# A change to a kernel

A Trainium2 kernel in raw Bass for eight cores. Each change is traced through the code before it is run; then its result is given, and at the end why.

## The inputs

From the reference program:

~~~python
kernel_name = 'mk_prb_d1_jaxref_2048_6486e7'
def setup_inputs(seed: int = 0):
    np.random.seed(seed)
    _w = jnp.asarray
    def _L0_attn_setup():
        import jax, jax.numpy as jnp
        import numpy as np
        D_MODEL = 2048
        NUM_HEADS = 16
        NUM_GROUPS = 4
        HEAD_DIM = D_MODEL // NUM_HEADS
        ROPE_THETA = 10000.0
        def apply_rope(x):
            B, S, H, Dh = x.shape
            inv_freq = 1.0 / ROPE_THETA ** (jnp.arange(0, Dh, 2, dtype=jnp.float32) / Dh)
            pos = jnp.arange(S, dtype=jnp.float32)
            ang = pos[:, None] * inv_freq[None, :]
            cos = jnp.cos(ang)[None, :, None, :]
            sin = jnp.sin(ang)[None, :, None, :]
            x1 = x[..., 0::2]
            x2 = x[..., 1::2]
            r1 = x1 * cos - x2 * sin
            r2 = x1 * sin + x2 * cos
            return jnp.stack([r1, r2], axis=-1).reshape(B, S, H, Dh)
        key = jax.random.key(seed)
        kx, kq, kk, kv, ko = jax.random.split(key, 5)
        B, S = (4, 4096)
        x = jax.random.normal(kx, (B, S, D_MODEL), dtype=jnp.float32)
        init = 0.02
        Wq = jax.random.normal(kq, (D_MODEL, D_MODEL), dtype=jnp.float32) * init
        Wk = jax.random.normal(kk, (D_MODEL, D_MODEL), dtype=jnp.float32) * init
        Wv = jax.random.normal(kv, (D_MODEL, D_MODEL), dtype=jnp.float32) * init
        Wo = jax.random.normal(ko, (D_MODEL, D_MODEL), dtype=jnp.float32) * init
        return {'x': x, 'Wq': Wq, 'Wk': Wk, 'Wv': Wv, 'Wo': Wo}
    _L0_attn_in = _L0_attn_setup()
    def _L0_ffn_setup():
        import jax, jax.numpy as jnp
        import numpy as np
        DIM = 2048
        HID = 5632
        ZERO_POINT = 128.0
        def _qlinear(x, wq, scale):
            W = (wq.astype(jnp.float32) - ZERO_POINT) * scale[:, None]
            return jnp.einsum('bsd,hd->bsh', x, W)
        key = jax.random.key(seed)
        ks = jax.random.split(key, 7)
        B, S = (4, 2048)
        sg = jax.random.uniform(ks[1], (HID,)) * (0.02 / np.sqrt(DIM)) + 0.0001
        su = jax.random.uniform(ks[3], (HID,)) * (0.02 / np.sqrt(DIM)) + 0.0001
        sd = jax.random.uniform(ks[5], (DIM,)) * (0.02 / np.sqrt(HID)) + 0.0001
        return {'x': jax.random.normal(ks[0], (B, S, DIM), dtype=jnp.float32), 'wq_gate': jax.random.randint(ks[2], (HID, DIM), 0, 256, dtype=jnp.int32), 's_gate': sg, 'wq_up': jax.random.randint(ks[4], (HID, DIM), 0, 256, dtype=jnp.int32), 's_up': su, 'wq_down': jax.random.randint(ks[6], (DIM, HID), 0, 256, dtype=jnp.int32), 's_down': sd}
    _L0_ffn_in = _L0_ffn_setup()
    _d = {
        "L0_attn_x": _L0_attn_in["x"],
        "L0_attn_Wq": _L0_attn_in["Wq"],
        "L0_attn_Wk": _L0_attn_in["Wk"],
        "L0_attn_Wv": _L0_attn_in["Wv"],
        "L0_attn_Wo": _L0_attn_in["Wo"],
        "L0_ffn_wq_gate": _L0_ffn_in["wq_gate"],
        "L0_ffn_s_gate": _L0_ffn_in["s_gate"],
        "L0_ffn_wq_up": _L0_ffn_in["wq_up"],
        "L0_ffn_s_up": _L0_ffn_in["s_up"],
        "L0_ffn_wq_down": _L0_ffn_in["wq_down"],
        "L0_ffn_s_down": _L0_ffn_in["s_down"],
    }
    _x0 = _d["L0_attn_x"]
    _d["L0_attn_x"] = jax.random.normal(jax.random.fold_in(jax.random.key(seed), 1), (2, 8192, 2048), dtype=_x0.dtype)
    del _x0
    return _d
~~~

## The kernel

This version passes the check below. Parts that the changes do not touch are left out, as marked.

~~~python
import numpy as np
import contextlib
import ml_dtypes
import concourse.bass as bass
import concourse.mybir as mybir
from concourse.bass_utils import run_bass_kernel_spmd
F32 = mybir.dt.float32
BF16 = mybir.dt.bfloat16
U8 = mybir.dt.uint8
AF = mybir.ActivationFunctionType
ALU = mybir.AluOpType
AX = mybir.AxisListType
# ... lines 13 to 17 left out
NCH = 2
NGRP = CH // 8
NBAT = NGRP // 4
# ... lines 21 to 24 left out
KB = 1024
# ... lines 26 to 28 left out
AHEAD = 4
X1A, X2B, DAB, S1, SA, SB, S2 = range(7)
D1, D7, D2, D5, D6 = range(5)
class Unit:
    def __init__(self, kind, c, u, i, nj):
        self.kind = kind
# ... lines 35 to 45 left out
        un = Unit(kind, c, len(units), n[kind], nj)
# ... lines 47 to 69 left out
def build_program():
# ... lines 71 to 75 left out
    dwo = nc.dram_tensor("wo", [8, 128, 4096], BF16, kind="ExternalInput").ap()
# ... lines 77 to 90 left out
    def at(name, shape, dt, o):
        k = names[name] = names.get(name, 0) + 1
        return nc.alloc_sbuf_tensor_at(f"{name}_{k}", shape, dt, offset=BASE + o)
    X7 = at("X7", [128, 7 * 4096], BF16, 0)
    Qb = at("Qb", [128, 16384], BF16, 56 * KB)
    Vb = at("Vb", [128, 16384], BF16, 88 * KB)
    Kb = at("Kb", [128, 16384], BF16, 120 * KB)
    xbuf = [at("xbuf", [128, 2048], F32, o * KB) for o in (56, 64, 72, 80, 120, 128, 136, 144)]
    xn_b = [at("xn_b", [128, 2048], BF16, (88 + 4 * k) * KB) for k in range(4)]
    TX = at("TX", [128, 8192], BF16, 104 * KB)
    xpre = at("xpre", [128, 2048], F32, 188 * KB)
    xpre_n = at("xpre_n", [128, 2048], BF16, 188 * KB)
    xn_l = [at("xn_l", [128, 2048], BF16, o * KB) for o in (24, 28, 32, 36, 140, 144, 148, 16)]
    attn = [at("attn", [128, 8192], BF16, (120 + 16 * k) * KB) for k in range(2)]
# ... lines 105 to 112 stand in the diff
        "fz": [at("raw", [128, 6144], BF16, o * KB) for o in (140, 167)],
    }
    DF = {
        "all": [at("wdf", [128, 5120], BF16, o * KB) for o in (160, 178)],
# ... lines 117 to 123 stand in the diff
           (at("sta", [128, 2048], F32, 188 * KB), 0, 1024, 512)]
    G = at("gate", [128, 2048], BF16, 188 * KB)
    ST = [at("st", [128, 2048], F32, o * KB) for o in (0, 8)]
# ... lines 127 to 133 stand in the diff
        t = at(name, shape, dt, m)
        m += nbytes
        return t
    eye_f = ata("eye_f", [128, 128], F32, 512)
    eye_b = ata("eye_b", [128, 128], BF16, 256)
# ... lines 139 to 151 left out
    ri4 = ata("ri4", [128, 12], F32, 48)
    assert BASE + m <= 229376 - 512, f"sbuf over budget: {BASE + m}"
    pq = nc.alloc_psum_tensor("pq", [128, 2048], F32)
    p3 = pq[:, 1536:2048]
    pb4 = nc.alloc_psum_tensor("pb4", [128, 1024], BF16)
    pb5 = nc.alloc_psum_tensor("pb5", [128, 1024], BF16)
    pb6 = nc.alloc_psum_tensor("pb6", [128, 1024], BF16)
    pb7 = nc.alloc_psum_tensor("pb7", [128, 1024], BF16)
    BA = [pq[:, 0:512], pb4[:].bitcast(F32)]
    BB = [pq[:, 512:1024], pb5[:].bitcast(F32)]
    BC = [pq[:, 1024:1536], pb6[:].bitcast(F32)]
    BF = [p3, p3]
# ... lines 164 to 171 stand in the diff
    s_eye = sem("s_eye")
    s_scl = sem("s_scl")
# ... lines 174 to 203 left out
    v_c = sem("v_c")
    a_qe = sem("a_qe")
# ... lines 206 to 211 left out
    p_tp = sem("p_tp")
    v_y = sem("v_y")
# ... lines 214 to 227 stand in the diff
    PER = len(UNITS) // NCH
    GU0 = 24
    WO0 = GU0 + 2 * AHEAD
    EF0 = WO0 + 8
    FA0 = EF0 + 2 * (GP[0] - AHEAD)
    FZ0 = PER - 8
    EIGHT = list(range(GU0, WO0)) + list(range(EF0, PER))
    TILES = (0, 4, 1, 5, 2, 6, 3, 7)
    BLOCKS = [(b % 2) * 16 + b // 2 for b in range(NBAT)]
    def stage(un):
        return un.kind if un.kind in ("fa", "fz") else "all"
    def raw_of(un):
        return RAW[stage(un)][un.u % 2]
    def df_of(un):
        return DF[stage(un)][un.u % 2]
    def banks(un):
        return 1 if GU0 <= un.u - un.c * PER < WO0 else un.u % 2
    def before(un):
        for v in range(un.u - 1, -1, -1):
# ... lines 247 to 255 stand in the diff
        return t[:, o:o + 512]
    def parts(place):
        t, first, far, near = place
        return view(t, first, [[far, 2], [near, 2], [1, 512]])
    def loads(un):
        k = un.u - un.c * PER
        if un.ct < 0:
            return un.c * 16 + (k // 2 + 1 if k < GU0 else GU0 // 2 + (k - WO0) // 2 + 1)
        return un.c * len(EIGHT) // 2 + EIGHT.index(k) // 2 + 1
    def view(t, off, dims):
        row = t[:].ap[0][0]
        return bass.AP(t, off, [[row, 128]] + dims)
    def operand(un, name, j):
        if un.kind in ("qkv", "gate", "up"):
# ... lines 270 to 279 stand in the diff
            return 7 * j + name
        if j < AHEAD:
            return 4 * j + name if name < SA else 16 + 3 * j + name - SA
# ... lines 283 to 295 left out
    def diff(un, k, j):
        o = (k * un.nj + j) * 128
        return df_of(un)[:, o:o + 128]
    def qkv_dst(un, b, tb):
        ob = 2 * un.pr + b
        slot = PERM[ob] if un.mat == 0 else ob
        return DST[un.mat][:].rearrange("p (g s i) -> p g s i", s=NH, i=8)[:, tb * 64:(tb + 1) * 64, slot, :]
    def by8(ap):
        return ap.rearrange("p (g i) -> p g i", i=8)
    def issue_x(e, k, half):
        rows = TILES[k] * 128 + 64 * half
        e.dma_start(xbuf[k][64 * half:64 * half + 64, :], dx[rows:rows + 64, :]).then_inc(s_x[k], 16)
    def sync_program(e):
# ... lines 309 to 326 left out
        def store_ahead(i):
            e.wait_ge(a_pn, i + 1)
# ... lines 329 to 334 stand in the diff
                e.wait_ge(v_c, 6 * un.u + 6)
                e.dma_start(scr_parts(un), parts(STW[0])).then_inc(s_do[0], 16)
            else:
                e.wait_ge(a_we, 2 * un.i + 2)
                e.wait_ge(v_c, 6 * un.u + 6)
                e.dma_start(scr_parts(un), parts(STW[1])).then_inc(s_do[1], 16)
        def load_last(un):
# ... lines 342 to 347 left out
            else:
                e.wait_ge(p_prod, 7 * (un.c * PER + FZ0))
# ... lines 350 to 362 left out
        for c in range(NCH):
            base = c * PER
            if c == 0:
                for k in range(8):
                    issue_x(e, k, 0)
                load_raw(UNITS[base])
                load_raw(UNITS[base + 1])
                load_ahead(0)
            for k in range(2, GU0):
                load_raw(UNITS[base + k])
                if c == 0 and k % 2 == 1 and k < 18:
# ... lines 374 to 379 stand in the diff
                if k + 2 < 8:
                    load_raw(UNITS[base + WO0 + k + 2])
                store_partial(UNITS[base + WO0 + k])
            load_last(UNITS[base + FZ0])
            load_last(UNITS[base + FZ0 + 1])
# ... lines 385 to 405 left out
    def gpsimd_program(e):
# ... lines 407 to 412 left out
        def load_raw(un):
            u = un.u
            k = u - un.c * PER
            if k in (FA0, FA0 + 1):
                e.wait_ge(p_prod, 7 * (un.c * PER + EF0))
# ... lines 418 to 420 left out
            elif k == FZ0:
                e.wait_ge(p_prod, 7 * (un.c * PER + FA0 + 8))
# ... lines 423 to 428 left out
            elif un.kind == "up":
                src = dwu[GOFF[un.g] + un.j]
# ... lines 431 to 451 stand in the diff
            if un.g == 0 and un.op == 0:
                e.wait_ge(s_do[0], 16 * 4 * (un.c + 1))
                e.wait_ge(s_do[1], 16 * 4 * (un.c + 1))
            e.dma_start(scr_parts(un), parts(STA[k]), accum_op=ALU.add).then_inc(s_acc[k], 16)
        for c in range(NCH):
            base = c * PER
            load_raw(UNITS[base + EIGHT[0]])
# ... lines 459 to 473 stand in the diff
        def wait_b(w):
            if w.kind == "qkv":
                e.wait_ge(a_qe, 2 * w.i + 1)
            elif w.kind == "wo":
# ... lines 478 to 486 left out
        def wait_c(w):
            if w.kind == "qkv":
                e.wait_ge(a_qe, 2 * w.i + 2)
# ... lines 490 to 493 left out
            elif w.kind == "up":
                e.wait_ge(v_a, 4 * w.i + 2)
            elif w.kind == "fa":
                e.wait_ge(a_f, 4 * w.i + 2)
# ... lines 498 to 503 stand in the diff
                ins = e.matmul(bank[banks(un)], weights(un, k, j), operand(un, name, j),
                               start=(first and j == 0), stop=(j == un.nj - 1), skip_group_check=True)
            ins.then_inc(p_prod, 1)
        def unit(un):
# ... lines 508 to 523 stand in the diff
                wait_b(w)
            if un.ct >= 0:
                e.wait_ge(a_ct, un.ct + 1)
# ... lines 527 to 532 stand in the diff
                e.wait_ge(v_xs, 5 * un.c + 2)
# ... lines 534 to 541 stand in the diff
                    e.wait_ge(v_y, 2 * w.i + 1)
            if k == 0:
# ... lines 544 to 551 stand in the diff
            if un.kind == "fz" and un.op > 0:
# ... lines 553 to 579 stand in the diff
                last = UNITS[c * PER + 15]
                e.wait_ge(a_qe, 2 * last.i + 2)
                e.wait_ge(v_c, 6 * last.u + 6)
# ... lines 583 to 586 left out
            for j in range(4):
                g = b * 4 + j
# ... lines 589 to 595 stand in the diff
                e.wait_ge(a_qe, 2 * last.i + 2)
# ... lines 597 to 626 stand in the diff
            e.wait_ge(v_f, 4 * un.i + 4)
            for h, bank, tiles in ((0, BAh[s], (2, 1)), (1, pb7[:], (0, 3))):
                if h == 1:
                    e.wait_ge(v_y, 2 * un.i)
                for j in range(4):
                    for b in range(2):
                        o = tiles[b] * 512 + j * 128
                        ins = e.transpose(bank[:, j * 256 + b * 128:j * 256 + (b + 1) * 128], ot[:, o:o + 128], eye_b[:])
                ins.then_inc(p_tp, 1)
        e.wait_ge(v_const, 4)
        for c in range(NCH):
            for i in range(8):
                n = 8 * c + i
                for h in range(2):
# ... lines 641 to 651 left out
                    elif c > 0:
                        e.wait_ge(v_y, 16 * c - 2)
                        if i == 1 and h == 1:
                            e.wait_ge(v_c, 6 * PER * c)
                    src = xn_b[n % 4] if c == 0 else xn_l[i]
                    for j in range(8):
                        kc = h * 8 + j
                        ins = e.transpose(pb[:, j * 128:(j + 1) * 128], src[:, kc * 128:(kc + 1) * 128], eye_b[:])
# ... lines 660 to 674 left out
    def vector_program(e):
        def diffs(un):
# ... lines 677 to 683 left out
            if k < 2:
                e.wait_ge(p_prod, 7 * PER * un.c)
# ... lines 686 to 691 left out
            e.tensor_tensor(view(df, 0, [[n, 3], [1, n]]), view(raw, 0, [[n, 3], [1, n]]),
                            view(raw, 3 * n, [[0, 3], [1, n]]), ALU.subtract).then_inc(v_df, 1)
            e.tensor_tensor(view(df, 3 * n, [[n, 2], [1, n]]), view(raw, n, [[n, 2], [1, n]]),
                            view(raw, 0, [[0, 2], [1, n]]), ALU.subtract).then_inc(v_df, 1)
        def unit(un):
# ... lines 697 to 717 stand in the diff
                e.wait_ge(s_scr[un.op % 2], 16 * (i // 2 + 1))
                ot, st = OT[un.op % 2], ST[un.op % 2]
# ... lines 720 to 723 left out
            e.tensor_tensor(s4[:], s4[:], BB[s], ALU.subtract).then_inc(v_c, 1)
            h0, h1 = 2 * (GOFF[un.g] + un.j), 2 * (GOFF[un.g] + un.j) + 1
            o0, o1 = 2 * un.op, 2 * un.op + 1
            if un.kind == "up":
                e.wait_ge(a_g, 4 * i + 4)
                if un.g == 0 and un.j < AHEAD:
                    e.wait_ge(p_av, NBAT * un.c + 6 * un.j + 4)
                if un.g == 0 and un.j == AHEAD:
                    e.wait_ge(s_do[1], 16 * 4 * (un.c + 1))
                e.scalar_tensor_tensor(act(un, SB, un.j), BB[s], suT[:, h0:h0 + 1], G[:, 0:512],
                                       ALU.mult, ALU.mult).then_inc(v_a, 1)
# ... lines 735 to 742 stand in the diff
                if un.g == 0 and un.j < AHEAD:
                    e.wait_ge(p_av, NBAT * un.c + 6 * un.j + 6)
                e.scalar_tensor_tensor(act(un, S2, un.j), BC[s], suT[:, h1:h1 + 1], G[:, 512:1024],
                                       ALU.mult, ALU.mult).then_inc(v_a, 1)
# ... lines 747 to 754 stand in the diff
            e.wait_ge(v_c, 6 * u + 3)
            if un.kind == "qkv":
                e.tensor_tensor(qkv_dst(un, 0, 0), by8(s4[:]), by8(BA[s]), ALU.add).then_inc(v_c, 1)
            elif un.kind == "wo":
                e.tensor_tensor(part(STW[un.op % 2], 2), s4[:], BA[s], ALU.add).then_inc(v_c, 1)
            else:
                e.tensor_tensor(s4[:], s4[:], BA[s], ALU.add).then_inc(v_c, 1)
            if un.kind == "up":
                e.wait_ge(v_c, 6 * u + 5)
                e.scalar_tensor_tensor(act(un, X1A, un.j), s4[:], suT[:, h0:h0 + 1], G[:, 1024:1536],
                                       ALU.mult, ALU.mult).then_inc(v_a, 1)
            if un.kind == "fz":
                e.wait_ge(v_c, 6 * u + 5)
                e.scalar_tensor_tensor(ot[:, 1024:1536], s4[:], sdT[:, o0:o0 + 1], st[:, 1024:1536],
# ... lines 769 to 776 stand in the diff
                e.tensor_tensor(qkv_dst(un, 1, 1), by8(s1[:]), by8(BF[s]), ALU.add).then_inc(v_c, 1)
            elif un.kind == "wo":
                e.tensor_tensor(part(STW[un.op % 2], 3), s1[:], BF[s], ALU.add).then_inc(v_c, 1)
            else:
                e.tensor_tensor(s1[:], s1[:], BF[s], ALU.add).then_inc(v_c, 1)
            if un.kind == "up":
                e.wait_ge(v_c, 6 * u + 6)
                e.scalar_tensor_tensor(act(un, X2B, un.j), s1[:], suT[:, h1:h1 + 1], G[:, 1536:2048],
                                       ALU.mult, ALU.mult).then_inc(v_a, 1)
                e.wait_ge(v_a, 4 * i + 4)
                if un.g == 0 and un.j < AHEAD:
                    e.wait_ge(p_av, NBAT * un.c + 8 * un.j + 7)
                e.tensor_tensor(act_pair(un, S1, SA, un.j), act_pair(un, SB, S2, un.j),
                                act_twice(un, X1A, un.j), ALU.add).then_inc(v_as, 1)
                e.wait_ge(v_as, 3 * i + 1)
                e.tensor_tensor(act_pair(un, SB, S2, un.j), act_pair(un, SB, S2, un.j),
                                act_twice(un, X2B, un.j), ALU.add).then_inc(v_as, 1)
                e.tensor_tensor(act(un, DAB, un.j), act(un, X1A, un.j), act(un, X2B, un.j),
                                ALU.subtract).then_inc(v_as, 1)
            if un.kind == "fz":
# ... lines 797 to 817 stand in the diff
            e.wait_ge(p_tp, 2 * un.i + 1)
            e.tensor_tensor(XR[k][:, 0:1024], BAh[s], XR[k][:, 0:1024], ALU.add).then_inc(v_y, 1)
            e.wait_ge(p_tp, 2 * un.i + 2)
            e.tensor_tensor(XR[k][:, 1024:2048], pb7[:], XR[k][:, 1024:2048], ALU.add).then_inc(v_y, 1)
        def stats_ahead(i):
# ... lines 823 to 825 left out
            for j in range(4):
                ins = e.bn_stats(bn6[:, 24 * sl + 6 * j:24 * sl + 6 * j + 6], xpre[:, 512 * j:512 * (j + 1)])
            ins.then_inc(v_bn, 1)
# ... lines 829 to 832 left out
        def scale_ahead(i):
# ... lines 834 to 836 left out
            e.reciprocal(rstd[:, sl:sl + 1], stdt[:, sl:sl + 1]).then_inc(v_rc, 1)
            e.wait_ge(v_rc, n + 1)
            e.tensor_scalar(nmr[:, sl:sl + 1], mv2[:, 2 * sl:2 * sl + 1], rstd[:, sl:sl + 1], -1.0,
                            ALU.mult, ALU.mult).then_inc(v_nmr, 1)
# ... lines 841 to 843 left out
        for c in range(NCH):
            def stats(i):
# ... lines 846 to 850 left out
                for j in range(4):
                    ins = e.bn_stats(bn6[:, 24 * sl + 6 * j:24 * sl + 6 * j + 6], xbuf[n][:, 512 * j:512 * (j + 1)])
# ... lines 853 to 875 left out
            def x_sum(name):
                x1a, x2b = X7[:, X1A * 4096:(X1A + 1) * 4096], X7[:, X2B * 4096:(X2B + 1) * 4096]
                x1b, x2a = TX[:, 0:4096], TX[:, 4096:8192]
# ... lines 879 to 885 left out
                elif name == SA:
                    e.tensor_tensor(dst, x1a, x2a, ALU.add).then_inc(v_xs, 1)
                elif name == DAB:
                    if c > 0:
                        e.wait_ge(p_tp, 16 * c)
                    e.tensor_tensor(dst, x1a, x2b, ALU.subtract).then_inc(v_xs, 1)
                elif name == S2:
                    if c > 0:
                        e.wait_ge(s_y[1], 32 * 4 * c)
                    e.tensor_tensor(dst, x2a, x2b, ALU.add).then_inc(v_xs, 1)
                else:
                    e.tensor_tensor(dst, x1a, x1b, ALU.add).then_inc(v_xs, 1)
# ... lines 898 to 905 left out
            else:
                for i in range(8):
# ... lines 908 to 910 left out
                    if i == 5:
                        diffs(UNITS[c * PER])
            x_sum(SB)
            x_sum(SA)
            x_sum(DAB)
            x_sum(S2)
            x_sum(S1)
# ... lines 918 to 924 stand in the diff
            if c + 1 == NCH:
                add_rows(UNITS[(c + 1) * PER - 1])
    def scalar_program(e):
# ... lines 928 to 954 left out
                e.wait_ge(v_c, 6 * w.u + 6)
        def unit(un):
# ... lines 957 to 963 stand in the diff
                n = 8 + k // 2
# ... lines 965 to 967 left out
            e.wait_ge(p_prod, 7 * u + 1)
# ... lines 969 to 988 stand in the diff
                e.activation(xpre_n[:], xpre[:], AF.Identity, bias=nmr[:, sl:sl + 1],
                             scale=rstd[:, sl:sl + 1]).then_inc(a_pn, 1)
            if un.kind == "qkv":
                e.wait_ge(v_c, 6 * u + 3)
                e.activation(qkv_dst(un, 0, 1), by8(BB[s]), AF.Copy).then_inc(a_qe, 1)
# ... lines 994 to 996 left out
                e.activation(qkv_dst(un, 1, 0), by8(BC[s]), AF.Copy).then_inc(a_qe, 1)
# ... lines 998 to 1000 left out
            if un.kind == "wo":
                st = STW[un.op % 2]
                if un.op >= 2 or un.c > 0:
                    e.wait_ge(s_do[un.op % 2], 16 * (i // 2))
                e.wait_ge(v_c, 6 * u + 3)
# ... lines 1006 to 1018 stand in the diff
                    e.wait_ge(v_a, 4 * i)
                if un.g == 0 and un.j == AHEAD:
                    e.wait_ge(s_do[0], 16 * 4 * (un.c + 1))
                if un.g == 1 and un.j == 0:
# ... lines 1023 to 1040 stand in the diff
                o0, o1 = 2 * un.op, 2 * un.op + 1
                st = STA[un.op % 2]
# ... lines 1043 to 1045 left out
                e.activation(part(st, 0), BB[s], AF.Copy, scale=sdT[:, o0:o0 + 1]).then_inc(a_f, 1)
                e.wait_ge(v_c, 6 * u + 4)
                e.activation(part(st, 1), BC[s], AF.Copy, scale=sdT[:, o1:o1 + 1]).then_inc(a_f, 1)
# ... lines 1049 to 1051 left out
                e.activation(part(st, 2), s4[:], AF.Copy, scale=sdT[:, o0:o0 + 1]).then_inc(a_f, 1)
                e.wait_ge(v_c, 6 * u + 6)
                e.activation(part(st, 3), s1[:], AF.Copy, scale=sdT[:, o1:o1 + 1]).then_inc(a_f, 1)
        def exponentials(c, b):
# ... lines 1056 to 1074 stand in the diff
                    issue_x(e, i, 1)
                e.wait_ge(v_const, 3)
            def evict_xnt(i):
# ... lines 1078 to 1086 left out
                e.activation(dst, PBQ[(2 * i) % 4].rearrange("p (k t) -> p k t", t=128), AF.Copy).then_inc(a_xnt, 1)
            if c == 0:
                for i in range(8):
# ... lines 1090 to 1096 left out
                    for h in range(2):
                        e.activation(xn_b[sl][:, h * 1024:(h + 1) * 1024], xbuf[n][:, h * 1024:(h + 1) * 1024], AF.Identity,
                                     bias=nmr[:, sl:sl + 1], scale=rstd[:, sl:sl + 1]).then_inc(a_xn, 1)
# ... lines 1100 to 1135 left out
def kernel(L0_attn_x, L0_attn_Wq, L0_attn_Wk, L0_attn_Wv, L0_attn_Wo,
# ... lines 1137 to 1139 left out
    wq, wk, wv, wo, wg, wu, wd = _prep_weights(
# ... lines 1141 to 1167 left out
~~~

## The check

Each version is built for the chip and then run in the instruction-level simulator with its race detector on. The run must end, and the outputs must be finite and agree with the reference within bounds. A version can fail by a data race, a semaphore race, a deadlock, NaN or inf, wrong values, a read of memory that it has not written, or a refusal by the build. The simulator fills memory that was never written with NaN and refuses most reads of bytes that still belong to an earlier tile.

## Change 1, to the kernel above

~~~diff
--- before.py
+++ after.py
@@ -105,8 +105,7 @@
     asum = at("asum", [128, 16384], BF16, 88 * KB)
     ASUM = {S1: 0, SA: 1024, DAB: 8192}
     act7 = at("act7", [128, 96 * 512], BF16, 56 * KB)
-    VTS = at("vT_s", [128, 2 * 528], BF16, 192 * KB)
-    ON = [at("o_n", [128, 512], BF16, 192 * KB + 2112 + 1024 * k) for k in range(2)]
+    VTS = at("vT_s", [128, 4 * 576], BF16, 192 * KB)
     RAW = {
         "all": [at("raw", [128, 4096], BF16, o * KB) for o in (152, 170)],
         "fa": [at("raw", [128, 5120], BF16, o * KB) for o in (130, 140)],
@@ -117,7 +116,7 @@
         "fa": [at("wdf", [128, 6400], BF16, o * KB) for o in (152, 170)],
         "fz": [at("wdf", [128, 7680], BF16, o * KB) for o in (152, 179)],
     }
-    SNAP = [at("snap", [128, 512], F32, 196 * KB + 256 + 2048 * k) for k in range(3)]
+    SNAP = [at("snap", [128, 512], F32, 196 * KB + 512 + 2048 * k) for k in range(3)]
     STW = [(at("stw", [128, 2048], F32, 188 * KB), 0, 1024, 512),
            (at("stw", [128, 4096], F32, 104 * KB), 512, 2048, 1024)]
     STA = [(at("sta", [128, 8192], F32, 165 * KB), 0, 4608, 512),
@@ -127,7 +126,7 @@
     OT = [at("outT", [128, 2048], BF16, o * KB) for o in (16, 20)]
     XR = [at("xres", [128, 2048], F32, o * KB) for o in (40, 48)]
     scl_stage = at("scl_stage", [44, 384], F32, 197 * KB)
-    m = 202 * KB + 256
+    m = 202 * KB + 512
     def ata(name, shape, dt, nbytes):
         nonlocal m
         m = (m + 63) // 64 * 64
@@ -164,8 +163,7 @@
     BAh = [pq[:, 0:512].bitcast(BF16), pb4[:]]
     PBQ = [pq[:, 512 * k:512 * (k + 1)].bitcast(BF16) for k in range(4)]
     pS = pb7[:].bitcast(F32)
-    pVT = pq[:, 1024:1536].bitcast(BF16)
-    pOT = pb7[:]
+    AVG = 172
     stx = contextlib.ExitStack()
     def sem(name):
         return stx.enter_context(nc.semaphore(name))
@@ -214,14 +212,12 @@
     p_sc = sem("p_sc")
     a_exp = sem("a_exp")
     v_one = sem("v_one")
-    p_vt = sem("p_vt")
-    a_vt = sem("a_vt")
+    s_vt = [sem(f"s_vt{k}") for k in range(4)]
+    s_ot = [sem(f"s_ot{k}") for k in range(2)]
     p_av = sem("p_av")
     v_ri = sem("v_ri")
-    v_on = sem("v_on")
-    p_ot = sem("p_ot")
-    a_at = sem("a_at")
-    g_at = sem("g_at")
+    a_on = sem("a_on")
+    v_at = sem("v_at")
     DST = [Qb, Kb, Vb]
     DW = [dwq, dwk, dwv]
     UNITS = schedule()
@@ -247,9 +243,19 @@
             if banks(UNITS[v]) == banks(un):
                 return UNITS[v]
         return None
-    def slots(un):
+    POINTS = [(4, 5), range(7), (0, 2, 4), range(7), (0, 2, 4), range(7), (0, 2, 4)]
+    FIRST = [sum(len(p) for p in POINTS[:r]) for r in range(len(POINTS))]
+    def step(un, n):
         r = un.u - un.c * PER - GU0
-        return [5 * r + n for n in range(5)] if 0 <= r < 7 else []
+        if not 0 <= r < len(POINTS) or n not in POINTS[r]:
+            return None
+        return FIRST[r] + list(POINTS[r]).index(n)
+    def o_n(b):
+        if b + 4 < NBAT:
+            return attn[BLOCKS[b + 4] // 16][:, BLOCKS[b + 4] % 16 * 512:(BLOCKS[b + 4] % 16 + 1) * 512]
+        return VTS[:, b % 4 * 576:b % 4 * 576 + 512]
+    def came(c, n, k):
+        return 16 * (NBAT // 2 * c + (n + 1 - k) // 2)
     def part(place, n):
         t, first, far, near = place
         o = first + n // 2 * far + n % 2 * near
@@ -270,10 +276,10 @@
             return X7[:, (name * 8 + j) * 512:(name * 8 + j + 1) * 512]
         if un.kind == "wo":
             if name in (X1A, SB):
-                return attn[name == SB][:, j * 512:(j + 1) * 512]
+                return view(attn[name == SB], j * 8, [[128, 64], [1, 8]])
             if name in (X2B, S2):
-                return attn[name == X2B][:, (8 + j) * 512:(9 + j) * 512]
-            return view(asum, ASUM[name] + j * 128, [[2048, 4], [1, 128]])
+                return view(attn[name == X2B], (8 + j) * 8, [[128, 64], [1, 8]])
+            return view(asum, ASUM[name] + j * 8, [[2048, 4], [64, 16], [1, 8]])
         return act(un, name, j)
     def slot(un, name, j):
         if un.g > 0:
@@ -329,6 +335,24 @@
             e.dma_start(xns[i], xpre_n[:]).then_inc(s_pst, 16)
         def load_rows(i):
             e.dma_start(xn_l[i][:], xns[i]).then_inc(s_xl[i], 16)
+        def turn_v(c, b):
+            t = NBAT * c + b
+            if b == 0:
+                last = UNITS[c * PER + GU0 - 1]
+                e.wait_ge(a_qe, 2 * last.i + 2)
+                e.wait_ge(v_c, 6 * last.u + 6)
+                e.wait_ge(v_one, c + 1)
+            if b >= 4:
+                e.wait_ge(p_av, t - 3)
+            e.dma_start_transpose(view(VTS, b % 4 * 576, [[144, 4], [1, 128]]),
+                                  Vb[:, BLOCKS[b] * 512:(BLOCKS[b] + 1) * 512]).then_inc(s_vt[b % 4], 16)
+        def turn_back(c, b):
+            t = NBAT * c + b
+            e.wait_ge(a_on, t + 1)
+            if t >= 2:
+                e.wait_ge(s_ot[b % 2], 16 * (t // 2))
+            e.dma_start_transpose(view(attn[BLOCKS[b] // 16], BLOCKS[b] % 16 * 512, [[128, 4], [1, 128]]),
+                                  o_n(b)).then_inc(s_ot[b % 2], 16)
         def store_partial(un):
             if un.op % 2 == 0:
                 e.wait_ge(a_we, 2 * un.i + 2)
@@ -374,6 +398,12 @@
                     store_ahead((k - 3) // 2)
                 if c == 0 and k % 2 == 0 and 4 <= k < 18:
                     load_ahead((k - 2) // 2)
+            for b in range(4):
+                turn_v(c, b)
+            for b in range(NBAT):
+                turn_back(c, b)
+                if b + 4 < NBAT:
+                    turn_v(c, b + 4)
             load_raw(UNITS[base + WO0])
             load_raw(UNITS[base + WO0 + 1])
             for k in range(8):
@@ -431,21 +461,6 @@
             else:
                 src = dwd[un.op][:, GOFF[un.g] * 512:(GOFF[un.g] + un.nj) * 512]
             e.dma_start(raw_of(un)[:, 0:un.nj * 512], src).then_inc(s_r8[u % 2], 16)
-        def attn_sums(c, q):
-            t = slice(128 * q, 128 * q + 128)
-            a = attn[0][:].rearrange("p (h t) -> p h t", t=512)
-            b = attn[1][:].rearrange("p (h t) -> p h t", t=512)
-            x1a, x2a, x1b, x2b = a[:, 0:8, t], a[:, 8:16, t], b[:, 0:8, t], b[:, 8:16, t]
-            n = 20 * c + 5 * q
-            e.wait_ge(a_at, NBAT * c + 8 * (q + 1))
-            e.tensor_tensor(view(asum, ASUM[S1] + 2048 * q, [[128, 8], [1, 128]]), x1a, x1b, ALU.add).then_inc(g_at, 1)
-            e.wait_ge(g_at, n + 1)
-            e.tensor_tensor(x1b, x1b, x2b, ALU.add).then_inc(g_at, 1)
-            e.tensor_tensor(view(asum, ASUM[SA] + 2048 * q, [[128, 8], [1, 128]]), x1a, x2a, ALU.add).then_inc(g_at, 1)
-            e.tensor_tensor(view(asum, ASUM[DAB] + 2048 * q, [[128, 8], [1, 128]]), x1a, x2b,
-                            ALU.subtract).then_inc(g_at, 1)
-            e.wait_ge(g_at, n + 3)
-            e.tensor_tensor(x2a, x2a, x2b, ALU.add).then_inc(g_at, 1)
         def add_partial(un):
             k = un.op % 2
             e.wait_ge(a_f, 4 * un.i + 4)
@@ -459,15 +474,7 @@
             load_raw(UNITS[base + EIGHT[1]])
             for n, k in enumerate(EIGHT):
                 if n + 2 < len(EIGHT):
-                    if k == GU0 + 6:
-                        attn_sums(c, 3)
                     load_raw(UNITS[base + EIGHT[n + 2]])
-                if k == GU0 + 1:
-                    attn_sums(c, 0)
-                if k == GU0 + 3:
-                    attn_sums(c, 1)
-                if k == GU0 + 5:
-                    attn_sums(c, 2)
                 if UNITS[base + k].kind == "fa":
                     add_partial(UNITS[base + k])
     def tensor_program(e):
@@ -498,6 +505,8 @@
             else:
                 e.wait_ge(v_f, 4 * w.i + 2)
         def product(un, bank, weights, k, name, first, last):
+            if un.kind == "wo" and un.op == 0 and name not in (X1A, X2B):
+                e.wait_ge(v_at, 20 * un.c + 15 + {S1: 1, SB: 2, SA: 3, DAB: 4, S2: 5}[name])
             for j in range(un.nj):
                 if un.kind in ("fa", "fz") and un.op == 0 and j == un.nj - 1 and name in (SB, SA, DAB):
                     e.wait_ge(v_as, 3 * (22 * un.c + GOFF[un.g] + GP[un.g] - 1) + (2 if name != DAB else 3))
@@ -508,16 +517,12 @@
             u, s = un.u, un.u % 2
             k = u - un.c * PER
             w = before(un)
-            steps = slots(un)
             if k == 0:
                 e.wait_ge(a_xnt, 8 * (un.c + 1))
                 e.wait_ge(v_xnt, 8 * (un.c + 1))
                 e.wait_ge(v_xs, 5 * un.c + 1)
             if k == WO0:
-                e.wait_ge(v_on, NBAT * (un.c + 1))
-                e.wait_ge(a_at, NBAT * (un.c + 1))
-                e.wait_ge(a_vt, NBAT * (un.c + 1))
-                e.wait_ge(g_at, 20 * (un.c + 1))
+                e.wait_ge(a_on, NBAT * (un.c + 1))
             if un.kind in ("fa", "fz") and un.op == 0:
                 e.wait_ge(v_as, 3 * (22 * un.c + GOFF[un.g] + GP[un.g] - 1))
             if w is not None:
@@ -527,6 +532,7 @@
             else:
                 e.wait_ge(s_raw[s], 16 * loads(un))
             product(un, BB, block, 0, SB, True, True)
+            attention(un, 0)
             if w is not None:
                 wait_c(w)
             if k == 0:
@@ -534,8 +540,7 @@
             product(un, BC, block, 3, SA, True, True)
             if un.kind == "qkv" and un.mat == 2:
                 scores(un.c, 4 * un.pr)
-            if steps:
-                attention(un.c, steps[0])
+            attention(un, 1)
             if w is not None:
                 e.wait_ge(v_c, 6 * w.u + 5)
                 if w.kind == "fz":
@@ -544,8 +549,7 @@
                 e.wait_ge(v_xs, 5 * un.c + 3)
             e.wait_ge(v_df, 2 * u + 1)
             product(un, BA, diff, D1, DAB, True, True)
-            if steps:
-                attention(un.c, steps[1])
+            attention(un, 2)
             e.wait_ge(a_sn, 3 * u + 1)
             e.wait_ge(v_df, 2 * u + 2)
             product(un, BB, diff, D5, X2B, False, True)
@@ -553,27 +557,25 @@
                 transposes(UNITS[u - 1])
             if un.kind == "qkv" and un.mat == 2:
                 scores(un.c, 4 * un.pr + 1)
-            if steps:
-                attention(un.c, steps[2])
+            attention(un, 3)
             e.wait_ge(a_sn, 3 * u + 2)
             product(un, BC, diff, D2, X1A, False, True)
             if un.kind == "qkv" and un.mat == 2:
                 scores(un.c, 4 * un.pr + 2)
-            if steps:
-                attention(un.c, steps[3])
+            attention(un, 4)
             e.wait_ge(a_sn, 3 * u + 3)
             if k == 0:
                 e.wait_ge(v_xs, 5 * un.c + 4)
             product(un, BA, diff, D7, S2, False, True)
             if un.kind == "qkv" and un.mat == 2:
                 scores(un.c, 4 * un.pr + 3)
-            if steps:
-                attention(un.c, steps[4])
+            attention(un, 5)
             if k == 0:
                 e.wait_ge(v_xs, 5 * un.c + 5)
             if u > 0:
                 e.wait_ge(v_c, 6 * u)
             product(un, BF, diff, D6, S1, True, True)
+            attention(un, 6)
         def scores(c, b):
             t = NBAT * c + b
             if b == 0:
@@ -589,7 +591,10 @@
                 e.matmul(pS[:, j * 128:(j + 1) * 128], Kb[:, g * 128:(g + 1) * 128],
                          Qb[:, g * 128:(g + 1) * 128], start=(j == 0), stop=False)
             e.matmul(pS, mkA[:], mkB[:], start=False, stop=True).then_inc(p_sc, 1)
-        def attention(c, b):
+        def attention(un, n):
+            c, b = un.c, step(un, n)
+            if b is None:
+                return
             t = NBAT * c + b
             if b == 0:
                 last = UNITS[c * PER + GU0 - 1]
@@ -597,30 +602,15 @@
                 e.wait_ge(v_c, 6 * last.u + 6)
                 e.wait_ge(a_exp, NBAT * (c + 1))
                 e.wait_ge(v_one, c + 1)
-            if b < NBAT:
-                if b >= 1:
-                    e.wait_ge(a_vt, t)
-                for j in range(4):
-                    g = BLOCKS[b] * 4 + j
-                    ins = e.transpose(pVT[:, j * 128:(j + 1) * 128], Vb[:, g * 128:(g + 1) * 128], eye_b[:])
-                ins.then_inc(p_vt, 1)
-            if 1 <= b <= NBAT:
-                e.wait_ge(a_vt, t)
-                if b >= 2:
-                    e.wait_ge(v_on, t - 1)
-                v = (b - 1) % 2 * 528
-                for j in range(4):
-                    g = BLOCKS[b - 1] * 4 + j
-                    ins = e.matmul(pq[:, j * 256:j * 256 + 129], Qb[:, g * 128:(g + 1) * 128],
-                                   VTS[:, v + j * 132:v + j * 132 + 129], start=True, stop=True)
-                ins.then_inc(p_av, 1)
-            if 2 <= b <= NBAT + 1:
-                e.wait_ge(v_on, t - 1)
-                if b >= 3:
-                    e.wait_ge(a_at, t - 2)
-                for j in range(4):
-                    ins = e.transpose(pOT[:, j * 128:(j + 1) * 128], ON[b % 2][:, j * 128:(j + 1) * 128], eye_b[:])
-                ins.then_inc(p_ot, 1)
+            e.wait_ge(s_vt[b % 4], 16 * (t // 4 + 1))
+            if t >= 2:
+                e.wait_ge(a_on, t - 1)
+            for j in range(4):
+                g = BLOCKS[b] * 4 + j
+                o = (b % 2 * 4 + j) * AVG
+                ins = e.matmul(pq[:, o:o + 129], Qb[:, g * 128:(g + 1) * 128],
+                               VTS[:, b % 4 * 576 + j * 144:b % 4 * 576 + j * 144 + 129], start=True, stop=True)
+            ins.then_inc(p_av, 1)
         def transposes(un):
             s = un.u % 2
             ot = OT[un.op % 2]
@@ -697,21 +687,22 @@
             u, s, i = un.u, banks(un), un.i
             k = u - un.c * PER
             s3, s4, s1 = SNAP
-            steps = slots(un)
             late = k in (FA0 + 7, FA0 + 8, FZ0)
+            if u > 0:
+                inverse(UNITS[u - 1], 6)
             if k != PER - 1 and not late:
                 diffs(UNITS[u + 1])
+            inverse(un, 0)
             if un.c == 0 and k < 16 and k % 2 == 1:
                 scale_ahead(k // 2)
             e.wait_ge(a_sn, 3 * u + 2)
             e.tensor_tensor(s4[:], s3[:], s4[:], ALU.add).then_inc(v_c, 1)
-            if steps:
-                normalize(un.c, steps[0] - 1)
+            inverse(un, 1)
             e.wait_ge(a_sn, 3 * u + 3)
             e.wait_ge(v_c, 6 * u + 1)
             e.tensor_tensor(s1[:], s4[:], s1[:], ALU.add).then_inc(v_c, 1)
-            if steps:
-                normalize(un.c, steps[1] - 1)
+            inverse(un, 2)
+            attn_sum(un, 0)
             if late:
                 diffs(UNITS[u + 1])
             if un.kind == "fz":
@@ -735,8 +726,8 @@
             if un.kind == "fz":
                 e.scalar_tensor_tensor(ot[:, 0:512], BB[s], sdT[:, o0:o0 + 1], st[:, 0:512],
                                        ALU.mult, ALU.add).then_inc(v_f, 1)
-            if steps:
-                normalize(un.c, steps[2] - 1)
+            inverse(un, 3)
+            attn_sum(un, 1)
             e.wait_ge(p_prod, 7 * u + 5)
             e.tensor_tensor(s1[:], s1[:], BC[s], ALU.subtract).then_inc(v_c, 1)
             if un.kind == "up":
@@ -747,8 +738,8 @@
             if un.kind == "fz":
                 e.scalar_tensor_tensor(ot[:, 512:1024], BC[s], sdT[:, o1:o1 + 1], st[:, 512:1024],
                                        ALU.mult, ALU.add).then_inc(v_f, 1)
-            if steps:
-                normalize(un.c, steps[3] - 1)
+            inverse(un, 4)
+            attn_sum(un, 2)
             if un.kind == "wo" and (un.op >= 2 or un.c > 0):
                 e.wait_ge(s_do[un.op % 2], 16 * (i // 2))
             e.wait_ge(p_prod, 7 * u + 6)
@@ -769,8 +760,8 @@
                                        ALU.mult, ALU.add).then_inc(v_f, 1)
                 if un.op > 0:
                     add_rows(UNITS[u - 1])
-            if steps:
-                normalize(un.c, steps[4] - 1)
+            inverse(un, 5)
+            attn_sum(un, 3)
             e.wait_ge(p_prod, 7 * u + 7)
             e.wait_ge(v_c, 6 * u + 4)
             if un.kind == "qkv":
@@ -797,21 +788,41 @@
                 e.wait_ge(v_c, 6 * u + 6)
                 e.scalar_tensor_tensor(ot[:, 1536:2048], s1[:], sdT[:, o1:o1 + 1], st[:, 1536:2048],
                                        ALU.mult, ALU.add).then_inc(v_f, 1)
-        def normalize(c, b):
-            if not 0 <= b < NBAT:
+            attn_sum(un, 4)
+        def inverse(un, n):
+            b = step(un, n)
+            if b is None:
                 return
-            t = NBAT * c + b
-            r = ri4[:, b % 3 * 4:b % 3 * 4 + 4]
-            av = pq[:, 0:1024].rearrange("p (g d) -> p g d", d=256)
+            t = NBAT * un.c + b
+            av = view(pq, b % 2 * 4 * AVG + 128, [[AVG, 4], [1, 1]])
             e.wait_ge(p_av, t + 1)
             if t >= 3:
-                e.wait_ge(v_on, t - 2)
-            e.reciprocal(r.rearrange("p (g o) -> p g o", o=1), av[:, :, 128:129]).then_inc(v_ri, 1)
-            e.wait_ge(v_ri, t + 1)
-            if b >= 2:
-                e.wait_ge(p_ot, t - 1)
-            e.tensor_tensor(ON[b % 2][:].rearrange("p (g d) -> p g d", d=128), av[:, :, 0:128],
-                            view(ri4, b % 3 * 4, [[1, 4], [0, 128]]), ALU.mult).then_inc(v_on, 1)
+                e.wait_ge(a_on, t - 2)
+            e.reciprocal(view(ri4, b % 3 * 4, [[1, 4], [1, 1]]), av).then_inc(v_ri, 1)
+        def attn_sum(un, n):
+            k = un.u - un.c * PER - GU0
+            if k not in (2, 4, 6, 7):
+                return
+            c, q = un.c, (2, 4, 6, 7).index(k)
+            a, b = (view(attn[h], 2048 * q, [[128, 16], [1, 64]]) for h in range(2))
+            x1a, x1b = a, b
+            x2a, x2b = (view(attn[h], 2048 * q + 64, [[128, 16], [1, 64]]) for h in range(2))
+            def out(name):
+                return view(asum, ASUM[name] + 2048 * q, [[64, 16], [1, 64]])
+            if n == 0:
+                e.wait_ge(s_ot[0], came(c, 8 * (q + 1), 0))
+                e.wait_ge(s_ot[1], came(c, 8 * (q + 1), 1))
+                e.tensor_tensor(out(S1), x1a, x1b, ALU.add).then_inc(v_at, 1)
+            if n == 1:
+                e.wait_ge(v_at, 20 * c + 5 * q + 1)
+                e.tensor_tensor(x1b, x1b, x2b, ALU.add).then_inc(v_at, 1)
+            if n == 2:
+                e.tensor_tensor(out(SA), x1a, x2a, ALU.add).then_inc(v_at, 1)
+            if n == 3:
+                e.tensor_tensor(out(DAB), x1a, x2b, ALU.subtract).then_inc(v_at, 1)
+            if n == 4:
+                e.wait_ge(v_at, 20 * c + 5 * q + 3)
+                e.tensor_tensor(x2a, x2a, x2b, ALU.add).then_inc(v_at, 1)
         def add_rows(un):
             s, k = un.u % 2, un.op % 2
             e.wait_ge(s_res[k], 16 * (un.i // 2 + 1))
@@ -918,7 +929,7 @@
             for k in range(PER):
                 if k == GU0:
                     e.wait_ge(p_prod, 7 * (c * PER + GU0 - 8))
-                    e.memset(view(VTS, 128, [[132, 8], [1, 1]]), 1.0).then_inc(v_one, 1)
+                    e.memset(view(VTS, 128, [[144, 16], [1, 1]]), 1.0).then_inc(v_one, 1)
                 unit(UNITS[c * PER + k])
                 if c == 0 and k < 16 and k % 2 == 0:
                     stats_ahead(k // 2)
@@ -957,7 +968,6 @@
             u, s, i = un.u, banks(un), un.i
             k = u - un.c * PER
             s3, s4, s1 = SNAP
-            steps = slots(un)
             w = UNITS[u - 1] if u > 0 else None
             ahead = UNITS[u + 1] if k + 1 < PER and UNITS[u + 1].ct >= 0 else None
             if un.c == 0 and k < 16 and k % 2 == 1:
@@ -969,20 +979,21 @@
             if w is not None:
                 e.wait_ge(v_c, 6 * w.u + 1)
             e.activation(s3[:], BB[s], AF.Copy).then_inc(a_sn, 1)
+            if u > 0:
+                normalize(UNITS[u - 1], 6)
+            normalize(un, 0)
             e.wait_ge(p_prod, 7 * u + 2)
             if w is not None:
                 wait_s4(w)
             e.activation(s4[:], BC[s], AF.Copy).then_inc(a_sn, 1)
             if un.kind == "qkv" and un.mat == 2:
                 exponentials(un.c, 4 * un.pr)
-            if steps:
-                evict_step(un.c, steps[0])
+            normalize(un, 1)
             e.wait_ge(p_prod, 7 * u + 3)
             if w is not None:
                 wait_s1(w)
             e.activation(s1[:], BA[s], AF.Copy).then_inc(a_sn, 1)
-            if steps:
-                evict_step(un.c, steps[1])
+            normalize(un, 2)
             if un.c == 0 and k < 16 and k % 2 == 1:
                 sl = k // 2 % 4
                 e.wait_ge(v_nmr, 8 + k // 2 + 1)
@@ -1006,13 +1017,13 @@
                 e.activation(part(st, 0), BB[s], AF.Copy).then_inc(a_we, 1)
                 e.wait_ge(v_c, 6 * u + 4)
                 e.activation(part(st, 1), BC[s], AF.Copy).then_inc(a_we, 1)
-            if un.kind == "up" and steps:
-                evict_step(un.c, steps[2])
-                evict_step(un.c, steps[3])
+            if un.kind == "up":
+                normalize(un, 3)
+                normalize(un, 4)
             if ahead is not None and un.kind not in ("gate", "fa"):
                 center(ahead)
-            if un.kind == "up" and steps:
-                evict_step(un.c, steps[4])
+            if un.kind == "up":
+                normalize(un, 5)
             if un.kind == "gate":
                 h0, h1 = 2 * (GOFF[un.g] + un.j), 2 * (GOFF[un.g] + un.j) + 1
                 if i > 0:
@@ -1023,18 +1034,15 @@
                     e.wait_ge(s_acc[1], 16 * 4 * (un.c + 1))
                 e.wait_ge(v_c, 6 * u + 3)
                 e.activation(G[:, 0:512], BB[s], AF.Silu, scale=sgT[:, h0:h0 + 1]).then_inc(a_g, 1)
-                if steps:
-                    evict_step(un.c, steps[2])
+                normalize(un, 3)
                 e.wait_ge(v_c, 6 * u + 4)
                 e.activation(G[:, 512:1024], BC[s], AF.Silu, scale=sgT[:, h1:h1 + 1]).then_inc(a_g, 1)
-                if steps:
-                    evict_step(un.c, steps[3])
+                normalize(un, 4)
                 if ahead is not None:
                     center(ahead)
                 e.wait_ge(v_c, 6 * u + 5)
                 e.activation(G[:, 1024:1536], s4[:], AF.Silu, scale=sgT[:, h0:h0 + 1]).then_inc(a_g, 1)
-                if steps:
-                    evict_step(un.c, steps[4])
+                normalize(un, 5)
                 e.wait_ge(v_c, 6 * u + 6)
                 e.activation(G[:, 1536:2048], s1[:], AF.Silu, scale=sgT[:, h1:h1 + 1]).then_inc(a_g, 1)
             if un.kind == "fa":
@@ -1056,19 +1064,20 @@
             t = NBAT * c + b
             e.wait_ge(p_sc, t + 1)
             e.activation(Qb[:, b * 512:(b + 1) * 512], pS, AF.Exp, bias=shift_t[:], scale=RSQ).then_inc(a_exp, 1)
-        def evict_step(c, b):
-            t = NBAT * c + b
-            if b < NBAT:
-                e.wait_ge(p_vt, t + 1)
-                if b >= 2:
-                    e.wait_ge(p_av, t - 1)
-                e.activation(view(VTS, b % 2 * 528, [[132, 4], [1, 128]]),
-                             pVT[:, 0:512].rearrange("p (g d) -> p g d", d=128), AF.Copy).then_inc(a_vt, 1)
-            if 2 <= b <= NBAT + 1:
-                e.wait_ge(p_ot, t - 1)
-                half, at32 = BLOCKS[b - 2] // 16, BLOCKS[b - 2] % 16 * 4
-                e.activation(attn[half][:].rearrange("p (h gg i) -> p h gg i", gg=64, i=8)[:, :, at32:at32 + 4, :],
-                             pOT[:, 0:512].rearrange("p (g h i) -> p h g i", g=4, i=8), AF.Copy).then_inc(a_at, 1)
+        def normalize(un, n):
+            b = step(un, n)
+            if b is None:
+                return
+            t = NBAT * un.c + b
+            on = o_n(b)
+            e.wait_ge(v_ri, t + 1)
+            if b == NBAT - 4:
+                e.wait_ge(p_av, t + 1)
+            for j in range(4):
+                o = (b % 2 * 4 + j) * AVG
+                r = b % 3 * 4 + j
+                ins = e.activation(on[:, j * 128:(j + 1) * 128], pq[:, o:o + 128], AF.Copy, scale=ri4[:, r:r + 1])
+            ins.then_inc(a_on, 1)
         for c in range(NCH):
             if c == 0:
                 for i in range(8):
~~~

### Trace

1. Hunks in order.
   - `VTS` grows to 4 slots of 576 bf16 and `ON` goes. `SNAP` and the constants move up 256 bytes.
   - `pVT`/`pOT` go and `AVG = 172` comes.
   - Semaphores: `s_vt[4]`, `s_ot[2]`, `a_on`, `v_at` replace `p_vt`, `a_vt`, `v_on`, `p_ot`, `a_at`, `g_at`.
   - `slots` becomes `POINTS`/`step`, and `o_n` and `came` are added.
   - The `wo` operands are re-strided for a (group, head, token) layout of `attn` and `asum`.
   - Sync gains `turn_v`/`turn_back` (DMA transposes). GpSimd loses `attn_sums`.
   - Tensor: `product` waits on `v_at`, and `attention` holds only the A·V matmuls, into `pq` columns 0–1332.
   - Vector: `inverse` and `attn_sum`; the memset covers 16 ones columns. Scalar: `normalize` replaces `evict_step`.

2. SBUF places. `VTS` is 4·576·2 = 4608 bytes, 192 KB to 196 KB+512, and `SNAP` starts at 196 KB+512 and ends at 202 KB+512, where `m` starts. Growth is 256 bytes; the total cannot be formed because constants are left out. Transposes need 32-byte alignment according to the Trainium skill's DMA page: slots start every 1152 bytes (36·32) and groups every 288 bytes (9·32). Dtype is bf16, 128 partitions, issued from Sync, destination SBUF. This closes on the numbers.

3. Step schedule. The lengths of `POINTS` are 2,7,3,7,3,7,3, a sum of 32. NBAT must be 32, since `BLOCKS` maps two halves of 16. Unit r=0 has b=0,1; r=1 has 2–8; r=2 has 9–11; r=3 has 12–18; r=4 has 19–21; r=5 has 22–28; r=6 has 29–31. Each b gets one `attention`, one `inverse` and one `normalize`; point 6 is handled at the next unit's start on Vector and Scalar. The seven-point units are `up` units, where the printed calls cover 0–5.

4. V transposes. `turn_v` for b≥4 waits `p_av >= t-3`, so b=4 waits for block 0's matmuls, the last reader of slot 0. `attention` waits `s_vt[b % 4] >= 16*(t//4+1)`: t=0 gives 16, t=31 gives 128, t=32 gives 144, one increment per use. The ones are at 128+144n, n=0..15, four per slot, outside the 128-column writes. `turn_v(c, 0)` waits `v_one`. Closed.

5. Is `o_n` overwritten early? For b=0 it is the `attn` place of block `BLOCKS[4]`=2. `turn_back(4)` waits `s_ot[0] >= 32`, so turn_backs 0 and 2 have landed before that place is overwritten. For b=28..31 it is VTS slot b%4, whose reader is matmul b itself. `inverse` waits `p_av >= t+1` and `normalize` waits `v_ri >= t+1`, so it follows. The `attn` memory is `Kb`; `attention` at b=0 waits `a_exp >= NBAT*(c+1)`, so the scores are over. Closed.

6. `asum` lies over `Vb`. For q=0, S1 and SA take columns 0–2047 and DAB 8192–9215, inside V blocks 0–3 and 16–19, which are b=0..7. `attn_sum` n=0 waits `came(c,8,k)` = 64 on both semaphores at c=0: all eight turned back, hence V read. The last, q=3, waits 256 on each. Closed.

7. Layout. A turned-back group has columns h·8+i. `view(attn, j*8, [[128,64],[1,8]])` takes head j over 64 groups. `asum` holds 16 groups of 64 per q at stride 2048, and the operand reads `[[2048,4],[64,16],[1,8]]`. Sums match. First `wo` products: SB waits 17, SA 18, DAB 19, S1 16, S2 20, matching the five increments of q=3. X1A and X2B read places whose DMA arrival Vector has already waited for. Closed.

8. `act` over `Qb`. SB of j is block 17+3j, so b=6j+3 and the wait is 6j+4. S2 is b=6j+5 with wait 6j+6. S1 is b=8j+6 with wait 8j+7. For j=3, X1A is b=24 while the last wait is 24, but that unit is r=7, and Vector has passed `inverse` for b=31. Closed.

9. Deadlock in r=1? b=4 at point 2 needs `a_on >= 3`, block 2, normalized at point 0 after the s3 copy of the finished first product. b=6 needs block 4 at point 2, after the s1 copy, whose product is issued. b=7 needs block 5 at point 3, after p_prod 7u+4, issued. b=8 needs block 6 at point 4, after 7u+5. No cycle shows.

10. PSUM columns. Even b: 0, 172, 344, 516, ending at 645. Odd b: 688, 860, 1032, 1204, ending at 1333. With 512 columns a bank, no region crosses: 344+129=473, 860+129=989. Even blocks occupy bank 0 and, for j=3, bank 1. Odd blocks occupy bank 1 (j=0,1) and bank 2. Bank 1 is therefore in both halves of the double buffer.

11. Is matmul b ordered after the reads of block b-1 in bank 1? Tensor's only wait is `if t >= 2: e.wait_ge(a_on, t - 1)`, which covers block t-2. At t=1 there is no `a_on` wait. Take GU0: block 0's matmuls come at point 4, Tensor waits `a_sn >= 3u+3`, runs the S2 product, then writes 688–816 at point 5. Vector's reciprocal of block 0 reads 128, 300, 472 and 644, the last in bank 1, at `inverse(un, 4)`. Scalar reads 516–643 at `normalize(un, 4)`, placed after its third `a_sn` increment. Neither reader signals anything that Tensor waits for before point 5.

12. Does another wait order them in a middle trip? In r=1, b=3 at point 1 follows the BC product and waits `a_on >= 2`, block 1. Block 2's `normalize(un, 0)` comes after s3, and Tensor's first `a_sn` wait of that unit comes only after point 2. Block 2's columns 516–644 may be read while b=3 writes 688–988. It stays open there too.

13. Vector against Scalar. The reciprocal of t waits `a_on >= t-2`, covering t-3 only, so it may read bank 1 while Scalar still reads block t-1 there. The removed code held Tensor's matmuls by `v_on >= t-1` and did all reads of that result on Vector, so bank use was exclusive.

14. Is this harmful by the rules? The Trainium skill's PSUM page says that two engines on one bank and quadrant at the same time raise a collision even at disjoint columns, reads against reads included, and that guards must go by bank, not address. All 128 partitions are touched, so quadrants do not separate them. `start=True` clearing bits in bank 1 harms no data, since each group is a single matmul.

15. Weighing. Transposes, layout, sums, slots and waits hold in SBUF, and no deadlock appears. The one fault found is bank 1 of `pq`: Tensor writes block t with nothing ordering it after Vector's and Scalar's reads of block t-1, first at t=1 of chunk 0. The byte ranges are disjoint, so the remaining doubt is whether the detector judges these unordered accesses by bank. The forecast is a PSUM bank conflict.

Verdict before the run: it fails with a data race (chance of passing: 36 in 100).

### Result

The version failed with a data race.

~~~text
PsumBankConflict: PSUM bank conflict (core 0): DVE READ(pq) and the earlier PE WRITE(pq) both use PSUM bank 1, partitions 0-31, and nothing orders them: the earlier instruction is PE instruction #1689 and engine DVE is only synchronized with PE instructions through #1679.
Prior Instruction I-3292 :  PE Matmult out=[dt.float32@pq_set+860:[[2048, 128], [1, 129]]] in=[dt.bfloat16@vT_s_1_74_set+720:[[2304, 128], [1, 129]], dt.bfloat16@Qb_1_44_set+8320:[[16384, 128], [1, 128]]] start_tensor_calc=True stop_tensor_calc=True tile_size=(128, 128) tile_position=(0, 0) 
Current Instruction I-16256 : DVE Reciprocal out=[dt.float32@ri4_1_117_set:[[12, 128], [1, 4]]] in=[dt.float32@pq_set+128:[[2048, 128], [172, 4]]]  update:S[v_ri]++1
~~~

## Trying a fix

Step 11 found this fault. Vector's Reciprocal reads block 0 at 128, 300, 472 and 644; Tensor's Matmult #1689 writes block 1 at 860, also in bank 1. Vector is ordered only through #1679. Tensor must wait for block t-1's `a_on`, which also covers its reciprocal through `v_ri`.

~~~diff
--- before.py
+++ after.py
@@ -604,6 +604,6 @@
                 e.wait_ge(v_one, c + 1)
             e.wait_ge(s_vt[b % 4], 16 * (t // 4 + 1))
-            if t >= 2:
-                e.wait_ge(a_on, t - 1)
+            if t >= 1:
+                e.wait_ge(a_on, t)
             for j in range(4):
                 g = BLOCKS[b] * 4 + j
~~~

Each block's matmuls now follow both readers of the previous block, and the next reciprocal follows those matmuls through `p_av`, so bank 1 has one user at a time. The risk is a deadlock from the tighter wait. At every point in `POINTS` the preceding `inverse` and `normalize` need only products already issued, point 6 included. The left-out `center` lines and a fault hidden by the first remain the doubt. Chance of passing: 77 in 100.

The patched version passed the check.

The run confirms that the tighter wait ends without deadlock and that the detector reports no further conflict; the patched version was not run on a chip. It cures the fault by order. It gives up the overlap of a block's matmuls with the previous block's reads, even for results in bank 0 or 2 that share no bank. Another place to mend is the column layout: odd blocks could take bank 2 and `pb7`, which the printed lines leave idle in these units.

## Why change 1 failed

The deciding rule comes from the message and the Trainium skill's PSUM page: guard by bank and quadrant, not by address. That page reports a hardware collision with wrong reads even at disjoint columns, so a chip can be harmed whenever the accesses overlap in time (not run).

In the kernel before the change, `e.wait_ge(v_on, t - 1)` held each block's matmuls until the previous block had been read.

The trace in hindsight. The forecast was right, by the true cause. Steps 10 and 11 decided it: the column sums, then the missing wait at t=1. The message names the same two accesses, block 1's matmuls and block 0's reciprocal, at column 860 where step 11 names 688–816.

Step 3 inferred NBAT = 32 from `BLOCKS`, since `CH` is left out, and took the unit kinds from an unseen schedule. The result settles step 15's doubt: the detector judges by bank. The further conflicts of steps 12 and 13, Tensor against later reads and Vector against Scalar, were not reported; the one wait of the patched version orders both.

To carry over. When a change double-buffers matmul results inside one PSUM tensor, convert each half's column range to 2 KiB banks. If the waits cover only block t-2, blocks t and t-1 must share no bank within the same 32-partition quadrant.
